# A change to a kernel

A Trainium2 kernel in raw Bass. Each change is traced through the code before it is run; then its result is given, and at the end why.

## The inputs

From the reference program:

~~~python
kernel_name = 'mk_adaln_d1_jaxref_r4_ee8f5a'
_drawn_inputs = setup_inputs
def setup_inputs(seed: int=0):
    np.random.seed(seed)
    _w = jnp.asarray
    def _L0_attn_setup():
        import jax, jax.numpy as jnp
        import numpy as np
        DIM = 256
        HEADS = 16
        HEAD_DIM = DIM // HEADS
        SCALE = float(HEAD_DIM ** (-0.25))
        ROPE_BASE = 10000.0
        def apply_rope(x):
            B, N, H, D = x.shape
            half = D // 2
            inv_freq = 1.0 / ROPE_BASE ** (jnp.arange(half, dtype=jnp.float32) / half)
            freqs = jnp.arange(N, dtype=jnp.float32)[:, None] * inv_freq[None, :]
            cos = jnp.cos(freqs)[None, :, None, :].astype(x.dtype)
            sin = jnp.sin(freqs)[None, :, None, :].astype(x.dtype)
            x1, x2 = (x[..., :half], x[..., half:])
            return jnp.concatenate([x1 * cos - x2 * sin, x1 * sin + x2 * cos], axis=-1)
        key = jax.random.key(seed)
        k1, k2, k3 = jax.random.split(key, 3)
        x = jax.random.normal(k1, (4, 1024, DIM), dtype=jnp.float32)
        w_qkv = jax.random.normal(k2, (DIM, 3 * DIM), dtype=jnp.float32) * 0.02
        w_out = jax.random.normal(k3, (DIM, DIM), dtype=jnp.float32) * 0.02
        return {'x': x, 'w_qkv': w_qkv, 'w_out': w_out}
    _L0_attn_in = _L0_attn_setup()
    def _L0_ffn_setup():
        import jax, jax.numpy as jnp
        import numpy as np
        B, S, D, H, E = (2, 512, 256, 1024, 8)
        key = jax.random.key(seed)
        k0, k1, k2, k3 = jax.random.split(key, 4)
        x = jax.random.normal(k0, (B, S, D), dtype=jnp.float32)
        router_w = jax.random.normal(k1, (E, D), dtype=jnp.float32) * 0.02
        w1 = jax.random.normal(k2, (E, D, H), dtype=jnp.float32) * 0.02
        w2 = jax.random.normal(k3, (E, H, D), dtype=jnp.float32) * 0.02
        return {'x': x, 'router_w': router_w, 'w1': w1, 'w2': w2}
    _L0_ffn_in = _L0_ffn_setup()
    _L0_c = _w((lambda *s: np.random.randn(*s).astype(np.float32) * 0.05)(8, 256))
    _L0_wmod = _w((lambda *s: np.random.randn(*s).astype(np.float32) * 0.05)(256, 6 * 256) * 256 ** (-0.5))
    _d = {'L0_attn_x': _L0_attn_in['x'], 'L0_attn_w_qkv': _L0_attn_in['w_qkv'], 'L0_attn_w_out': _L0_attn_in['w_out'], 'L0_ffn_router_w': _L0_ffn_in['router_w'], 'L0_ffn_w1': _L0_ffn_in['w1'], 'L0_ffn_w2': _L0_ffn_in['w2'], 'L0_c': _L0_c, 'L0_wmod': _L0_wmod}
    _x0 = _d['L0_attn_x']
    _d['L0_attn_x'] = jax.random.normal(jax.random.fold_in(jax.random.key(seed), 1), (8, 512, 256), dtype=_x0.dtype)
    del _x0
    return _d
def setup_inputs(seed=0):
    import zlib
    import numpy as np
    out = dict(_drawn_inputs(seed))
    spreads = {}
    factors = {'L0_attn_w_qkv': 8.0,
     'L0_attn_w_out': 8.0,
     'L0_ffn_router_w': 3.299,
     'L0_ffn_w1': 2.946,
     'L0_ffn_w2': 2.867,
     'L0_c': 2.839,
     'L0_wmod': 2.832}
    for name, (base, spread) in spreads.items():
        noise = np.random.default_rng([zlib.crc32(name.encode()), seed]).standard_normal(out[name].shape)
        drawn = base * np.exp(spread * noise) if base else spread * noise
        out[name] = jnp.asarray(drawn.astype(out[name].dtype))
    for name, factor in factors.items():
        out[name] = (out[name] * factor).astype(out[name].dtype)
    return out
~~~

## The kernel

This version passes the check below. Parts that the changes do not touch are left out, as marked.

~~~python
from contextlib import ExitStack
import numpy as np
import concourse.bass as bass
from concourse import mybir
ALU = mybir.AluOpType
ACT = mybir.ActivationFunctionType
AX_X = mybir.AxisListType.X
F32 = mybir.dt.float32
F16 = mybir.dt.float16
BF16 = mybir.dt.bfloat16
I32 = mybir.dt.int32
U32 = mybir.dt.uint32
P = 128
B, S, D = 8, 512, 256
NH, HD = 16, 16
E, H = 8, 1024
KT = D // P
MT = H // P
CPB = S // P
NC = B * CPB
# ... lines 21 to 24 left out
PIECE = 2 * EW // CPB
CUT = PIECE // 2
MAXB = (2 * T + E * (P - 1)) // P
# ... lines 28 to 36 left out
ORDER_PE = (("aT", 4), ("ear", 3), ("sc1", 3), ("pj", 4), ("hT", 0), ("h2T", 6), ("Tk", 2), ("pv0", 3), ("v", 0),
            ("Tq", 2), ("pv1", 3), ("lg", 6), ("state", 2), ("sc0", 2), ("qk", 0))
ORDER_DVE = (("st2", 5), ("st", 0), ("mv2", 5), ("mv", 0), ("ve", 0), ("f", 2), ("sl0", 3), ("nb", 0), ("rope", 1),
             ("stl", 3), ("x1", 4), ("hTe", 0), ("sl1", 3), ("wlo", 1), ("vlo", 0), ("den", 3), ("rec", 3), ("at", 3))
ORDER_POOL = (("rs", 0), ("shk", 2), ("slo", 2), ("wb", 4), ("R", 1), ("xm2", 5), ("h2", 5))
ORDER_ACT = (("exp", 2), ("sh0", 3), ("shq", 2), ("sth", 3), ("aTe", 4), ("xn", 0), ("sh1", 3), ("whi", 1),
             ("kTs", 2), ("xn2", 5), ("vhi", 0), ("h2Te", 6), ("qTs", 2), ("lge", 6))
ORDER_SP = (("ldx", 0), ("modg", 6), ("modb", 7), ("so", 6), ("ro", 6), ("ld", 0), ("modgb", 6), ("gb", 6))
OPENING_PE = {0: (("hT", 0), ("qk", 0), ("v", 0)), 1: (("hT", 0), ("mod1", 0), ("v", 0), ("qk", 0))}
OPENING_DVE = {0: (("st", 0), ("mv", 0), ("ve", 0), ("nb", 0), ("hTe", 0)),
               1: (("st", 0), ("mv", 0), ("ve", 0), ("nb", 0), ("rope", 1), ("vlo", 1), ("hTe", 0), ("wlo", 1), ("vlo", 0))}
OPENING_ACT = {0: (("xn", 0),), 1: (("xn", 0), ("vhi", 1), ("whi", 1), ("vhi", 0))}
CLOSING = 28
CLOSING_PE = (("aT", 24), ("ear", 25), ("sc1", 25), ("pv0", 25), ("Tk", 26), ("state", 26), ("pj", 24), ("Tq", 26),
    ("hT", 28), ("h2T", 22), ("pv1", 25), ("sc0", 26), ("lg", 22), ("v", 28), ("qk", 28), ("aT", 25), ("sc1", 26),
    ("ear", 26), ("pj", 25), ("state", 27), ("Tk", 27), ("hT", 29), ("h2T", 23), ("pv0", 26), ("Tq", 27), ("lg", 23),
    ("v", 29), ("pv1", 26), ("sc0", 27), ("qk", 29), ("aT", 26), ("ear", 27), ("sc1", 27), ("Tk", 28), ("state", 28),
    ("hT", 30), ("pj", 26), ("h2T", 24), ("Tq", 28), ("pv0", 27), ("lg", 24), ("pv1", 27), ("sc0", 28), ("v", 30),
    ("qk", 30), ("sc1", 28), ("aT", 27), ("Tk", 29), ("h2T", 25), ("ear", 28), ("state", 29), ("pv0", 28), ("Tq", 29),
    ("hT", 31), ("lg", 25), ("pj", 27), ("sc0", 29), ("pv1", 28), ("qk", 31), ("Tk", 30), ("sc1", 29), ("aT", 28),
    ("v", 31), ("ear", 29), ("pv0", 29), ("pj", 28), ("Tq", 30), ("pv1", 29), ("state", 30), ("sc0", 30), ("aT", 29),
    ("ear", 30), ("h2T", 26), ("pj", 29), ("sc1", 30), ("Tk", 31), ("lg", 26), ("pv0", 30), ("Tq", 31), ("pv1", 30),
    ("sc0", 31), ("state", 31), ("aT", 30), ("ear", 31), ("h2T", 27), ("sc1", 31), ("lg", 27), ("pv0", 31), ("pj", 30),
    ("pv1", 31), ("h2T", 28), ("aT", 31), ("lg", 28), ("pj", 31), ("h2T", 29), ("lg", 29), ("h2T", 30), ("lg", 30),
    ("h2T", 31), ("lg", 31))
CLOSING_DVE = (("f", 26), ("st2", 23), ("sl0", 25), ("st", 28), ("mv", 28), ("stl", 25), ("mv2", 23), ("st", 29),
    ("ve", 28), ("rope", 27), ("nb", 28), ("sl1", 25), ("x1", 24), ("mv", 29), ("hTe", 28), ("st2", 24), ("mv2", 24),
    ("den", 25), ("st", 30), ("rec", 25), ("ve", 29), ("at", 25), ("nb", 29), ("f", 27), ("sl0", 26), ("vlo", 28),
    ("rope", 28), ("stl", 26), ("sl1", 26), ("x1", 25), ("mv", 30), ("st2", 25), ("hTe", 29), ("mv2", 25), ("wlo", 27),
    ("ve", 30), ("f", 28), ("den", 26), ("rec", 26), ("vlo", 29), ("at", 26), ("stl", 27), ("nb", 30), ("sl0", 27),
    ("rope", 29), ("hTe", 30), ("x1", 26), ("sl1", 27), ("f", 29), ("st", 31), ("st2", 26), ("mv", 31), ("den", 27),
    ("rec", 27), ("mv2", 26), ("ve", 31), ("stl", 28), ("at", 27), ("sl0", 28), ("nb", 31), ("rope", 30), ("vlo", 30),
    ("sl1", 28), ("wlo", 28), ("f", 30), ("hTe", 31), ("x1", 27), ("den", 28), ("st2", 27), ("rec", 28), ("sl0", 29),
# ... lines 70 to 77 stand in the diff
    ("R", 29), ("xm2", 25), ("shk", 29), ("rs", 31), ("slo", 29), ("h2", 25), ("R", 30), ("shk", 30), ("wb", 26),
    ("slo", 30), ("xm2", 26), ("R", 31), ("wb", 27), ("rs", 32), ("wb", 28), ("shk", 31), ("h2", 26), ("slo", 31),
    ("xm2", 27), ("wb", 29), ("h2", 27), ("rs", 33), ("rs", 34), ("xm2", 28), ("h2", 28), ("wb", 30), ("xm2", 29),
    ("h2", 29), ("rs", 35), ("xm2", 30), ("h2", 30), ("rs", 36), ("xm2", 31), ("h2", 31), ("wb", 31))
CLOSING_ACT = (("exp", 26), ("sh0", 25), ("shq", 26), ("whi", 27), ("sth", 25), ("aTe", 24), ("sh1", 25), ("kTs", 26),
    ("xn", 28), ("xn2", 23), ("qTs", 26), ("h2Te", 22), ("exp", 27), ("lge", 22), ("sh0", 26), ("shq", 27),
    ("vhi", 28), ("sth", 26), ("xn", 29), ("aTe", 25), ("sh1", 26), ("xn2", 24), ("kTs", 27), ("h2Te", 23),
    ("exp", 28), ("qTs", 27), ("vhi", 29), ("sth", 27), ("lge", 23), ("shq", 28), ("sh0", 27), ("xn2", 25),
    ("whi", 28), ("aTe", 26), ("xn", 30), ("sh1", 27), ("kTs", 28), ("exp", 29), ("h2Te", 24), ("qTs", 28),
    ("sth", 28), ("shq", 29), ("lge", 24), ("sh0", 28), ("whi", 29), ("vhi", 30), ("xn", 31), ("xn2", 26), ("sh1", 28),
    ("kTs", 29), ("h2Te", 25), ("aTe", 27), ("exp", 30), ("qTs", 29), ("lge", 25), ("shq", 30), ("sth", 29),
    ("sh0", 29), ("sh1", 29), ("aTe", 28), ("vhi", 31), ("kTs", 30), ("exp", 31), ("qTs", 30), ("shq", 31),
    ("sh0", 30), ("aTe", 29), ("sth", 30), ("h2Te", 26), ("xn2", 27), ("sh1", 30), ("kTs", 31), ("qTs", 31),
    ("xn2", 28), ("sh0", 31), ("lge", 26), ("sth", 31), ("aTe", 30), ("h2Te", 27), ("sh1", 31), ("lge", 27),
    ("xn2", 29), ("whi", 30), ("h2Te", 28), ("aTe", 31), ("xn2", 30), ("lge", 28), ("h2Te", 29), ("whi", 31),
    ("xn2", 31), ("lge", 29), ("h2Te", 30), ("lge", 30), ("h2Te", 31), ("lge", 31))
CLOSING_SP = (("so", 22), ("ldx", 28), ("ldx", 29), ("so", 23), ("ro", 22), ("ldx", 30), ("ld", 28), ("ro", 23),
    ("so", 24), ("ldx", 31), ("ld", 29), ("modb", 24), ("ro", 24), ("so", 25), ("ld", 30), ("so", 26), ("gb", 22),
    ("gb", 23), ("modgb", 24), ("gb", 24), ("ro", 25), ("ro", 26), ("so", 27), ("gb", 25), ("gb", 26), ("ro", 27),
    ("gb", 27), ("ld", 31), ("so", 28), ("ro", 28), ("gb", 28), ("so", 29), ("ro", 29), ("so", 30), ("ro", 30),
    ("so", 31), ("gb", 29), ("ro", 31), ("gb", 30), ("gb", 31))
NORM2 = 5
BOTH_NORMS = ("ve", "rs", "nb")
LAG_C = 2
NOWHERE = 2 * T
OUT = -3e38
ROUND = 1.5 * 2 ** 23
HALF_DOWN = 0.5 - 0.5 / P
GB = 8
TG = 8
AHEAD = 5
SHARE_AHEAD = 1
SOON = 28
class At:
    def __init__(self, b, c, unroll):
        self.unroll, self.b, self.c = unroll, b + c // unroll, c % unroll
        self.n = self.b * unroll + self.c
        self.p = self.c % 2
        self.pairs = self.b * (unroll // 2) + self.c // 2
    def slot(self, count):
        return self.c % count, self.b * (self.unroll // count) + self.c // count
    def back(self, k):
        return At(self.b, self.c - k, self.unroll)
    def inside(self, count):
        return not isinstance(self.n, int) or 0 <= self.n < count
def wait(eng, sem, value, most=None):
    if isinstance(value, int):
        if most is not None:
# ... lines 126 to 129 left out
def adaln_block(nc, x, w_qkv, w_out, router_w, w1, w2, c_in, wmod, rope_cos, rope_sin, out):
    ctx = ExitStack()
    with ctx:
        def sb(name, shape, dt=F32):
            return ctx.enter_context(nc.sbuf_tensor(name, shape, dt))
# ... lines 135 to 143 left out
        share_d = nc.dram_tensor("shares", (T, E), F32, kind="Internal").ap()
        w1s = [[[sb(f"w1{part}_k{k}_{g}", [P, E * CUT], F16) for g in range(2)] for k in range(KT)]
               for part in ("hi", "lo")]
        w2s = [sb(f"w2_{j}", [P, E * 2 * CUT], F16) for j in range(MT // 2)]
        stage = sb("stage", [P, 2, PIECE])
        ident = sb("ident", [P, P])
        ident16 = sb("ident16", [P, P], F16)
        mask_row = sb("mask_row", [P, 2, P], BF16)
        later = sb("later", [P, 2, P // 2], BF16)
        upto = sb("upto", [P, P], F16)
        ones = sb("ones", [P, P], F16)
        minus_half = sb("minus_half", [P, 2])
        cos_t = sb("cos_t", [P, CPB, HD // 2])
        sin_t = sb("sin_t", [P, CPB, 2, HD // 2])
        wq = sb("wq", [P, KT, 3 * D])
        wo = sb("wo", [P, KT, D])
        rw32 = sb("rw32", [P, KT, E])
# ... lines 161 to 166 left out
        logits = sb("logits", [P, E, NC])
        xt = sb("xt", [P, 2 * CPB * D])
# ... lines 169 to 172 left out
        nb = sb("nb", [P, 2])
# ... lines 174 to 178 left out
        v16 = sb("v16", [P, CPB, 2, NH, VW], F16)
        qst = sb("qst", [P, NH, 4, HD], F16)
        kst = sb("kst", [P, NH, 4, HD], F16)
        qstT = sb("qstT", [P, 8 * P], F16)
        kstT = sb("kstT", [P, 8 * P], F16)
        amhi = sb("amhi", [P, 2, 2, 4 * P], F16)
        amlo = sb("amlo", [P, 2, 2, 4 * P], F16)
        state = sb("state", [P, 2, 2, NH * VW], F16)
        den = sb("den", [P, NH])
        attn = sb("attn", [P, D])
        aT = sb("aT", [P, D])
        x1 = sb("x1", [P, 2, D])
        h2 = sb("h2", [P, 2, D])
        h2T = sb("h2T", [P, D])
        places = sb("places", [P, P], F16)
        blocks = sb("blocks", [P, TB], F16)
        rev = sb("rev", [P, E, NC], F16)
        chunks_before = sb("chunks_before", [P, E // 2, NC + 1], F16)
        row_id = sb("row_id", [P, NC])
        id16 = sb("id16", [P, NC, 2], F16)
        small = feat[:, 0:8 * NC].rearrange("p (k i) -> p k i", k=8)
        slots = ra[:, 0:4 * NC].rearrange("p (u k i) -> p u k i", u=2, k=2)
        in_block, in_place = (ra[:, (4 + u) * NC:(5 + u) * NC].bitcast(F16) for u in range(2))
# ... lines 202 to 206 left out
        shares = w_q[:, 3 * D:3 * D + E * NC]
# ... lines 208 to 211 left out
        xg = [t[:, q * 2 * D:(q + 1) * 2 * D] for t in (xt, stage[:, :, :].rearrange("p q n -> p (q n)"))
# ... lines 213 to 220 left out
        yw = x1
        places_in = (am_flat.bitcast(F16), *(t[:, :, :, :].rearrange("p g o n -> p (g o n)") for t in (amhi, amlo)))
        blocks_in = (xt[:, :].bitcast(F16), rb[:, :].bitcast(F16))
# ... lines 224 to 226 left out
        def group_of(parts, g, n):
            for part in parts:
                if g < part.shape[1] // (n * TG):
                    return part[:, g * n * TG:(g + 1) * n * TG].rearrange("p (n t) -> p n t", t=TG)
                g -= part.shape[1] // (n * TG)
        def late(t, lo, n, rows=P):
            half = t.shape[1] // 2
            return t[:, half:2 * half].bitcast(F32)[0:rows, lo:lo + n]
        wmod_raw = [[late(w2s[(k * 3 + j) // 4], (k * 3 + j) % 4 * 512, 512) for j in range(3)] for k in range(KT)]
        rw_raw = late(w2s[2], 1280, D, E)
        c_raw = late(w2s[2], 1536, D, B)
        c_exp = late(w2s[2], 1792, KT * B).rearrange("p (k b) -> p k b", k=KT)
        mod_s = (late(w2s[3], 0, 4 * D, B), late(w1s[1][0][0], 0, 2 * D, B))
        iota_i = late(w2s[3], 1152, P).bitcast(I32)
        tile_i = late(w2s[3], 1280, NC).bitcast(I32)
        rev_i = late(w2s[3], 1344, E * NC).bitcast(I32)
        cT = late(w2s[3], 1312, KT * B).rearrange("p (k b) -> p k b", k=KT)
        gate_s = late(w1s[1][0][0], 512, 2 * D, B).rearrange("p (q n) -> p q n", q=2)
        gate_a = late(w1s[1][0][1], 0, 2 * D, B).rearrange("p (q n) -> p q n", q=2)
        gates = late(w1s[1][0][1], 2 * D, 2 * D, B).rearrange("p (q n) -> p q n", q=2)
# ... lines 247 to 254 stand in the diff
        odds = flat[:, 1280:1792].rearrange("p (k n) -> p k n", k=2)
        odds4 = odds.rearrange("p k (u n) -> p k u n", u=2)
        odd_sum = flat[:, 1792:2048].rearrange("p (k n) -> p k n", k=2)
        fits = mod_b[:, 0:E * TB].rearrange("p (e j) -> p e j", e=E)
        def counters(prefix, names):
            return {k: sem(prefix + k) for k in names.split()}
        a_ = counters("a_", "st mv ve rs nb xn hT hTe v vhi vlo qk rope R exp f shq shk slo Tq qTs Tk kTs"
                            " state sth stl ear sc0 sh0 sl0 sc1 sh1 sl1 pv0 pv1 den rec at aT aTe pj"
                            " wb x1 st2 mv2 xn2 xm2 h2 h2T h2Te lg lge whi wlo")
        s_x = [sem(f"s_x{c}") for c in range(CPB)]
        s_modb = sem("s_modb")
        s_modg = sem("s_modg")
# ... lines 267 to 279 left out
        c_ = counters("c_", "gi gs xh xl xT xTe hA hB lA lB sA sB gA gB glA glB y yl ys yw")
# ... lines 281 to 289 left out
        def x_slot(a):
            return xt[:, bass.ds((a.b % 2) * (CPB * D) + a.c * D, D)]
# ... lines 292 to 300 left out
        def closing_of(order, works):
            def steps():
                for name, n in order:
                    works[name](At(n // CPB, n % CPB, CPB))
            return steps
        def steps_a(step, order, after={}, closing=None):
            for n in range(CLOSING if closing else NC + max(lag for _, lag in order)):
                step(At(n // CPB, n % CPB, CPB))
# ... lines 309 to 331 left out
        def lg_ps(m):
            return h2_bank(m)[:, D:D + E]
# ... lines 334 to 338 left out
        marks = {}
# ... lines 340 to 346 left out
        def _(dve):
# ... lines 348 to 351 left out
            link(v.tensor_scalar(c_exp, c_exp, 1.0, None, ALU.add))
            link(v.reciprocal(c_exp, c_exp))
            link(v.tensor_tensor(cT, c_ps, c_exp, ALU.mult))
            marks["silu"] = link.n
            dve.wait_ge(s_pool, POOL_FIRST)
            def rest_of_modulation():
                dve.wait_ge(s_modr, 4)
                link(v.tensor_scalar(gate_s, gates, 0.0, 1e30, ALU.is_ge, ALU.mult))
                link(v.scalar_tensor_tensor(out=gate_a, in0=gate_s, scalar=-GATE_MIN, in1=gates,
                                            op0=ALU.add, op1=ALU.min))
                link(v.tensor_scalar(gate_s, gates, 0.0, -1e30, ALU.is_lt, ALU.mult))
                for q, k in enumerate(("ga", "gb")):
                    o = MOD[k]
                    link(v.scalar_tensor_tensor(out=mod_s[o // (4 * D)][:, o % (4 * D):o % (4 * D) + D],
                                                in0=gate_s[:, q, :], scalar=GATE_MIN, in1=gate_a[:, q, :],
                                                op0=ALU.add, op1=ALU.max))
                marks["mod"] = link.n
            def stats(src, k, done):
                v.bn_stats(st[:, k, :], src).then_inc(a_[done], 1)
            def mean_var(m, k, ready, done):
                wait(dve, a_[ready], m.n + 1)
                if m.n > CLOSING - k * NORM2:
                    wait(dve, a_["nb"], m.n + k * NORM2)
                v.bn_aggr(mv[:, k, :], st[:, k, :]).then_inc(a_[done], 1)
            def steadied(m):
                wait(dve, a_["mv"], m.n + 1, NC)
                wait(dve, a_["mv2"], m.n - NORM2 + 1)
                wait(dve, a_["rs"], m.n)
                v.tensor_scalar(var[:, :], mv[:, :, 1], LN_EPS, None, ALU.add).then_inc(a_["ve"], 1)
            def offset(m):
# ... lines 382 to 384 left out
                v.scalar_tensor_tensor(out=nb[:, :], in0=mv[:, :, 0], scalar=-1.0, in1=rstd[:, :],
                                       op0=ALU.mult, op1=ALU.mult).then_inc(a_["nb"], 1)
# ... lines 387 to 391 left out
            def first_modulation():
                dve.wait_ge(s_pe, PE_MOD_A)
                for q, add in enumerate((0.0, 1.0)):
                    n_ = slice(q * KT * B, (q + 1) * KT * B)
                    link(v.tensor_scalar(mod_t[:, n_], bank[1][:, n_], add, None, ALU.add))
            def h_modulated(m):
# ... lines 398 to 402 left out
                for k in range(KT):
                    last = v.tensor_scalar(hT[:, m.p, k * P:(k + 1) * P], bank[0][:, k * P:(k + 1) * P],
                                           mod_t[:, bass.ds((KT + k) * B + m.b, 1)], mod_t[:, bass.ds(k * B + m.b, 1)],
                                           ALU.mult, ALU.add)
# ... lines 407 to 411 left out
            def rope(m):
# ... lines 413 to 420 left out
                v.tensor_tensor(ra[:, :].rearrange("p (h d) -> p h d", d=half_d),
                                bank[1][:, :].rearrange("p (h d) -> p h d", d=half_d),
                                cos_t[:, m.c:m.c + 1, :].broadcast_to([P, 4 * NH, half_d]), ALU.mult)
                v.tensor_tensor(rb[:, :].rearrange("p (h o d) -> p h o d", o=2, d=half_d), qk[:, :, ::-1, :],
                                sin_t[:, m.c:m.c + 1, :, :].broadcast_to([P, 2 * NH, 2, half_d]), ALU.mult)\
                    .then_inc(a_["rope"], 1)
            def features(m):
                wait(dve, a_["exp"], m.n + 1)
                v.scalar_tensor_tensor(out=feat[:, :], in0=feat[:, :], scalar=1.0, in1=rb[:, :],
                                       op0=ALU.min, op1=ALU.add).then_inc(a_["f"], 1)
# ... lines 431 to 435 left out
            def state_low(m):
                if m.c == CPB - 1:
                    return
                wait(dve, a_["sth"], (CPB - 1) * m.b + m.c + 1)
# ... lines 440 to 442 left out
                last.then_inc(a_["stl"], 1)
            sums = bank[7][:, 0:NH * VW].rearrange("p (h w) -> p h w", w=VW)
            def denominator(m):
                wait(dve, a_["pv1"], m.n + 1)
                wait(dve, a_["at"], m.n)
                v.tensor_scalar(den[:, :], sums[:, :, HD], DEN_MIN, None, ALU.max).then_inc(a_["den"], 1)
            def reciprocal(m):
                wait(dve, a_["den"], m.n + 1)
                v.reciprocal(den[:, :], den[:, :]).then_inc(a_["rec"], 1)
            def quotient(m):
                wait(dve, a_["rec"], m.n + 1)
                wait(dve, a_["aT"], m.n)
                v.tensor_tensor(attn[:, :].rearrange("p (h d) -> p h d", d=HD), sums[:, :, 0:HD],
                                den[:, :].rearrange("p (h u) -> p h u", u=1).broadcast_to([P, NH, HD]),
                                ALU.mult).then_inc(a_["at"], 1)
            def residual(m):
                wait(dve, a_["pj"], m.n + 1)
                wait(dve, s_out[m.p], 16 * m.pairs)
                v.tensor_tensor(x1[:, m.p, :], bank[2][:, D:2 * D], x_slot(m), ALU.add).then_inc(a_["x1"], 1)
            def second_stats(m):
                wait(dve, a_["x1"], m.n + 1)
                if m.n > CLOSING - NORM2:
                    wait(dve, a_["mv2"], m.n)
                stats(x1[:, m.p, :], 1, "st2")
            def weights_low(m):
                wait(dve, a_["whi"], m.n + 1)
                for half in range(2):
# ... lines 470 to 517 stand in the diff
            dve.wait_ge(s_pe, PE_RANK)
            link(v.tensor_scalar(part, local[:, :, NC], 1.0 / P, HALF_DOWN, ALU.mult, ALU.add))
            link(v.tensor_scalar(nblk, part, ROUND, -ROUND, ALU.add, ALU.add))
            link(v.tensor_tensor_scan(nblk_c, ones_e, nblk, 0.0, ALU.mult, ALU.add))
            marks["nblk"] = link.n
            link(v.tensor_tensor(base, nblk_c, nblk, ALU.subtract))
            link(v.scalar_tensor_tensor(out=places_e, in0=each_i(base), scalar=float(P), in1=local[:, :, 0:NC],
                                        op0=ALU.mult, op1=ALU.add))
            link(v.tensor_tensor(places_e, places_e, chosen, ALU.mult))
            link(v.tensor_reduce(slots[:, 0, 0, :], over_e(places_e), AX_X, ALU.max))
            link(v.tensor_reduce(slots[:, 0, 1, :], over_e(places_e), AX_X, ALU.add))
            link(v.tensor_tensor(slots[:, 0, 1, :], slots[:, 0, 1, :], slots[:, 0, 0, :], ALU.subtract))
            def by_list(t):
                return t.rearrange("p (i k) -> p k i", k=2)
            link(v.tensor_scalar(slots[:, 1], slots[:, 0], 1.0 / P, -1.0 / P - HALF_DOWN, ALU.mult, ALU.add))
            link(v.tensor_scalar(by_list(in_block), slots[:, 1], ROUND, -ROUND, ALU.add, ALU.add))
            link(v.scalar_tensor_tensor(out=by_list(in_place), in0=by_list(in_block), scalar=-float(P), in1=slots[:, 0],
                                        op0=ALU.mult, op1=ALU.add))
            dve.wait_ge(s_pool, POOL_TWO)
            link(v.reciprocal(odd_sum[:, 1, 0:NC], odd_sum[:, 1, 0:NC]))
            marks["two"] = link.n
            dve.wait_ge(s_gb, 16 * NC)
            dve.wait_ge(s_act, ACT_TILES)
            def spread(t, g, n):
                return t[:, g * TG:(g + 1) * TG].rearrange("p (u t) -> p u t", u=1).broadcast_to([P, n, TG])
            def block_tiles(g):
                v.tensor_tensor(group_of(blocks_in, g, TB), blocks_by_tile, spread(in_block, g, TB), ALU.is_equal)\
# ... lines 545 to 548 left out
            for g_ in range(groups):
                v.tensor_tensor(group_of(places_in, g_, P), places_by_tile, spread(in_place, g_, P), ALU.is_equal)
# ... lines 551 to 553 left out
                v.tensor_tensor(group_of(blocks_in, g_, TB), group_of(blocks_in, g_, TB), spread(id_flat, g_, TB),
                                ALU.mult).then_inc(b_["tile"], 1)
# ... lines 556 to 558 left out
            link(v.tensor_scalar(upper, table, 0.0, -1.0, ALU.is_gt, ALU.mult))
            link(v.scalar_tensor_tensor(out=index[:, :, 0], in0=table, scalar=float(T // 2), in1=upper,
                                        op0=ALU.add, op1=ALU.add))
# ... lines 562 to 564 left out
            link(v.scalar_tensor_tensor(out=index[:, :, 1], in0=index[:, :, 0], scalar=float(E), in1=e_row[:, :],
                                        op0=ALU.mult, op1=ALU.add))
# ... lines 567 to 576 left out
            for c in range(UC - 2, -1, -1):
                link(v.scalar_tensor_tensor(out=digits, in0=digits, scalar=float(E), in1=eight[:, :, c],
                                            op0=ALU.mult, op1=ALU.add))
            G = TB // UC
            link(v.tensor_copy(block_e[:, 0:G], digits))
            marks["block_e"] = link.n
            rows = index[:, :, 0]
            nobody, chunk_i = feat[:, TB:2 * TB].bitcast(I32), feat[:, 2 * TB:3 * TB].bitcast(I32)
            link(v.tensor_scalar(nobody, table, 0.0, float(NOWHERE), ALU.is_equal, ALU.mult))
            link(v.tensor_scalar(chunk_i, rows, NC - 1, 7, ALU.bitwise_and, ALU.logical_shift_left))
            link(v.tensor_scalar(sidx[:, :], rows, 5, None, ALU.logical_shift_right))
            link(v.tensor_tensor(sidx[:, :], sidx[:, :], chunk_i, ALU.add))
            link(v.tensor_tensor(sidx[:, :], sidx[:, :], nobody, ALU.add))
# ... lines 590 to 595 left out
            v.tensor_copy(x16[:, 0, :], bank[0][:, 0:D].bitcast(F16)).then_inc(c_["xTe"], 1)
            row_low(At(0, 1, UC))
            def step_c(a):
                m = a.back(2)
                if m.inside(MAXB):
                    wait(dve, c_["yl"], m.n + 1)
                    v.tensor_tensor(y_sum, bank[1 + m.p][:, 0:D], y_low, ALU.add).then_inc(c_["ys"], 1)
# ... lines 603 to 607 left out
                if m.inside(MAXB):
                    wait(dve, c_["ys"], m.n + 1)
                    wait(dve, s_h[q], 16 * (m.slot(GB)[1] + 1))
                    v.scalar_tensor_tensor(out=yw[:, m.p, :], in0=y_sum, scalar=share[:, q:q + 1],
                                           in1=xg[q][:, D:2 * D], op0=ALU.mult, op1=ALU.mult)\
                        .then_inc(c_["yw"], 1)
                m = a.back(-1)
                if m.inside(MAXB):
                    wait(dve, c_["xT"], m.n + 1)
                    wait(dve, c_["hB"], m.n - 1)
                    v.tensor_copy(x16[:, m.p, :], bank[7 * m.p][:, 0:D].bitcast(F16)).then_inc(c_["xTe"], 1)
                if a.back(-2).inside(MAXB):
                    row_low(a.back(-2))
                if a.inside(MAXB):
                    for g, ready, done in ((0, "lA", "sA"), (1, "lB", "sB")):
                        wait(dve, c_[ready], a.n + 1)
                        dst = g32[:, a.p, g * 512:g * 512 + 512]
                        v.tensor_tensor(four(dst), quarters(g)[:, :, 0, :], four(h_low[g]), ALU.add)\
# ... lines 626 to 634 left out
        def _(pool):
# ... lines 636 to 690 left out
            def root(m):
                wait(pool, a_["ve"], m.n + 1)
                wait(pool, a_["nb"], m.n)
# ... lines 694 to 702 left out
            def first_gated_weights():
                pool.wait_ge(s_modg, 32)
                pool.wait_ge(s_ld["wo"], 16)
                g.tensor_tensor(wo_b[:, 0:KT * D].rearrange("p (k n) -> p k n", k=KT), wo[:, :, :],
                                mod_g[:, 0:D].rearrange("p (u n) -> p u n", u=1).broadcast_to([P, KT, D]), ALU.mult)\
                    .then_inc(a_["wb"], CPB)
            def gated_weights(m):
                if m.back(-CPB + m.c).inside(NC):
# ... lines 711 to 713 left out
                    k, lo = m.c // KT, m.c % KT * P
                    into = ((m.b + 1) % 2)
                    g.tensor_tensor(wo_b[:, bass.ds(into * (KT * D) + k * D + lo, P)], wo[:, k, lo:lo + P],
                                    mod_g[:, bass.ds(into * D + lo, P)], ALU.mult).then_inc(a_["wb"], 1)
            def stack_k(m):
# ... lines 719 to 721 left out
                if prev.inside(NC) and prev.c < CPB - 1:
                    wait(pool, a_["state"], (CPB - 1) * prev.b + prev.c + 1)
                f = feat[:, :].rearrange("p (q h u d) -> p q h u d", q=2, h=NH, u=1)
                g.tensor_copy(kst[:, :, 0:2, :], f[:, 1].broadcast_to([P, NH, 2, HD])).then_inc(a_["shk"], 1)
            def stack_low(m):
# ... lines 727 to 731 left out
                g.tensor_tensor(kst[:, :, 2:4, :], f[:, 1].broadcast_to([P, NH, 2, HD]), kst[:, :, 0:2, :],
                                ALU.subtract).then_inc(a_["slo"], 1)
            def rotated(m):
                wait(pool, a_["rope"], m.n + 1)
                g.tensor_tensor(ra[:, :], ra[:, :], rb[:, :], ALU.add).then_inc(a_["R"], 1)
# ... lines 737 to 748 left out
            pool.wait_ge(s_dve, marks["m1"])
# ... lines 750 to 752 left out
            pool.wait_ge(s_dve, marks["chosen"])
# ... lines 754 to 762 left out
            pool.wait_ge(s_dve, marks["two"])
# ... lines 764 to 767 left out
            pool.wait_ge(s_dve, marks["nblk"])
# ... lines 769 to 800 left out
            def step_c(a):
# ... lines 802 to 807 left out
                if m.inside(MAXB):
                    wait(pool, c_["yw"], m.n + 1)
                    wait(pool, s_sc, 16 * m.n)
                    g.indirect_dma_start(out_rows, bass.IndirectOffsetOnAxis(ap=si[:, m.c % GB:m.c % GB + 1], axis=0),
                                         yw[:, m.p, :], None, bounds_check=T - 1, oob_is_err=False,
                                         compute_op=ALU.add).then_inc(s_sc, 16)
# ... lines 814 to 816 left out
        def _(act):
# ... lines 818 to 823 left out
            def normalised(m, k, dst, src, ready, done):
                wait(act, a_["nb"], ready)
# ... lines 826 to 834 left out
            def earlier_done(m):
                prev = m.back(1)
                if prev.inside(NC) and prev.c > 0:
                    wait(act, a_["ear"], (CPB - 1) * prev.b + prev.c)
            def v_high(m):
                wait(act, a_["v"], m.n + 1)
                wait(act, a_["pv1"], m.n - CPB + 1)
                copy(v16[:, m.c, 0, :, 0:HD], bank[2][:, 0:D].rearrange("p (h d) -> p h d", d=HD))\
                    .then_inc(a_["vhi"], 1)
            def relu_exp(m):
                wait(act, a_["R"], m.n + 1)
                wait(act, a_["slo"], m.n)
                v.activation(rb[:, :], ra[:, :], ACT.Relu)
                v.activation(feat[:, :], ra[:, :], ACT.Exp).then_inc(a_["exp"], 1)
            def stack_q(m):
# ... lines 850 to 852 left out
                copy(qst[:, :, 0:3:2, :], f[:, 0].broadcast_to([P, NH, 2, HD])).then_inc(a_["shq"], 1)
            def q_copy(m):
# ... lines 855 to 857 left out
                copy(qstT[:, :], bank[3][:, :].bitcast(F16)).then_inc(a_["qTs"], 1)
            def k_copy(m):
                wait(act, a_["Tk"], m.n + 1)
                wait(act, a_["sc1"], m.n)
                copy(kstT[:, :], bank[3][:, :].bitcast(F16)).then_inc(a_["kTs"], 1)
# ... lines 863 to 866 left out
            def state_high(m):
                if m.c == CPB - 1:
                    return
                wait(act, a_["state"], (CPB - 1) * m.b + m.c + 1)
# ... lines 871 to 877 left out
            def h2_copy(m):
                wait(act, a_["h2T"], m.n + 1)
                wait(act, a_["lg"], m.n)
                copy(h2T[:, :], h2_bank(m)[:, 0:D]).then_inc(a_["h2Te"], 1)
            def logits_out(m):
                wait(act, a_["lg"], m.n + 1)
                copy(logits[:, :, bass.ds(m.n, 1)], lg_ps(m).rearrange("p (e u) -> p e u", u=1)).then_inc(a_["lge"], 1)
            def rows_of_modulation():
# ... lines 886 to 891 left out
                copy(rw32[:, :, :], bank[7][:, 0:KT * E].rearrange("p (k e) -> p k e", k=KT)).then_inc(s_modr, 1)
# ... lines 893 to 905 left out
            for dst, src, n in ((places_by_tile, places, P), (blocks_by_tile, blocks, TB)):
                copy(dst, src[:, :].rearrange("p (n u) -> p n u", u=1).broadcast_to([P, n, TG])).then_inc(s_act, 1)
            act.wait_ge(s_pool, marks["shifted"])
# ... lines 909 to 941 left out
        def _(pe):
# ... lines 943 to 962 left out
            pe.wait_ge(s_dve, marks["silu"])
# ... lines 964 to 984 left out
            def scores(m, g):
                if g == 0:
                    wait(pe, a_["qTs"], m.n + 1)
                    wait(pe, a_["kTs"], m.n + 1)
                    wait(pe, a_["sl1"], m.n)
                    if isinstance(m.n, int) and m.n == 0:
                        pe.wait_ge(s_modr, 4)
                else:
                    wait(pe, a_["sl0"], m.n + 1)
# ... lines 994 to 1009 left out
            def earlier(m):
# ... lines 1011 to 1013 left out
                wait(pe, a_["at"], m.n)
                wait(pe, a_["stl"], (CPB - 1) * m.b + m.c)
# ... lines 1016 to 1021 left out
            def attend(m, g):
                wait(pe, a_[f"sl{g}"], m.n + 1)
                if g == 0:
                    wait(pe, a_["vlo"], m.n + 1)
                    wait(pe, a_["at"], m.n)
                for h_ in range(HG * g, HG * g + HG):
                    o = bank[7][:, h_ * VW:(h_ + 1) * VW]
                    q = slice(h_ // 2 % 4 * P, (h_ // 2 % 4 + 1) * P)
                    hi, lo = amhi[:, g, h_ % 2, q], amlo[:, g, h_ % 2, q]
# ... lines 1031 to 1056 left out
            def v_product(m):
# ... lines 1058 to 1061 left out
                product(bank[2][:, 0:D], hT[:, m.p, :], w_qkv_k, slice(2 * D, 3 * D)).then_inc(a_["v"], 1)
            def qk_product(m):
# ... lines 1064 to 1067 left out
                product(bank[1][:, :], hT[:, m.p, :], w_qkv_k, slice(0, 2 * D)).then_inc(a_["qk"], 1)
            def q_transpose(m):
                wait(pe, a_["slo"], m.n + 1)
                bank_free(m, ("kTs", 0), ("qTs", -1))
                transpose_parts(bank[3], flat4(qst[:, :, :, :]), 8).then_inc(a_["Tq"], 1)
            def k_transpose(m):
                wait(pe, a_["slo"], m.n + 1)
                bank_free(m, ("qTs", -1), ("kTs", -1))
                transpose_parts(bank[3], flat4(kst[:, :, :, :]), 8).then_inc(a_["Tk"], 1)
            def state_product(m):
                if m.c == CPB - 1:
                    return
                wait(pe, a_["slo"], m.n + 1)
                wait(pe, a_["vlo"], m.n + 1)
                wait(pe, a_["stl"], (CPB - 1) * m.b + m.c)
# ... lines 1083 to 1090 left out
            def a_transpose(m):
                wait(pe, a_["at"], m.n + 1)
                bank_free(m, ("hTe", 3), ("aTe", -1))
                transpose_rows(bank[0][:, D:2 * D], attn).then_inc(a_["aT"], 1)
            def projection(m):
                wait(pe, a_["aTe"], m.n + 1)
                if m.c == 0:
                    wait(pe, a_["wb"], m.n + CPB)
                bank_free(m, ("vlo", 3), ("x1", -1))
                lo = (m.b % 2) * (KT * D)
                product(bank[2][:, D:2 * D], aT[:, :], [wo_b[:, bass.ds(lo + k * D, D)] for k in range(KT)], slice(0, D))\
                    .then_inc(a_["pj"], 1)
            def h2_transpose(m):
# ... lines 1104 to 1109 left out
                else:
                    wait(pe, a_["lge"], m.n - 1)
                transpose_rows(h2_bank(m)[:, 0:D], h2[:, m.p, :]).then_inc(a_["h2T"], 1)
            def router(m):
# ... lines 1114 to 1118 left out
                last.then_inc(a_["lg"], 1)
# ... lines 1120 to 1127 left out
            pe.wait_ge(s_dve, marks["chosen"])
# ... lines 1129 to 1152 left out
            pe.wait_ge(a_["wlo"], NC)
            pe.wait_ge(s_dve, marks["block_e"])
# ... lines 1155 to 1158 left out
            def step_c(a):
# ... lines 1160 to 1164 left out
                if a.inside(MAXB):
                    e = expert[a.n]
                    wait(pe, c_["xTe"], a.n + 1)
                    for mt in range(MT):
# ... lines 1169 to 1172 left out
                        for k in range(KT):
                            w_ = bass.ds(e * CUT + q * P, P)
                            both = x16[:, a.p, :].rearrange("p (q n) -> p q n", q=2)[:, :, k * P:(k + 1) * P]
# ... lines 1176 to 1201 left out
        def _(sp):
            def load_x(a):
                wait(sp, a_["x1"], a.n - 2 * CPB + 1)
                if isinstance(a.n, int):
                    wait(sp, a_["st"], a.n - CPB + 1)
                sp.dma_start(x_slot(a), x_rows[bass.ds(a.n * P, P), :]).then_inc(s_x[a.c], 16)
            def load_mod(dst, b, lo, n, done):
                sp.dma_start(dst[:, bass.ds((b % 2) * n * D, n * D)], mod_d[bass.ds(b, 1), lo * D:(lo + n) * D]
                             .broadcast_to([P, n * D])).then_inc(done, 16)
# ... lines 1211 to 1214 left out
            def next_gate(m):
                if m.c == 0 and m.back(-2 * CPB).inside(NC):
                    wait(sp, a_["wb"], m.n + CPB + 1)
                    load_mod(mod_g, m.b + 2, 2, 1, s_modg)
            def next_gate_rows(m):
                if m.c == 0 and m.back(-CPB).inside(NC):
                    wait(sp, s_gb, 16 * CPB * m.b)
                    load_mod(mod_gb, m.b + 1, 5, 1, s_modgb)
            def load_piece(a):
                wait(sp, a_["wlo"], a.n - 1)
# ... lines 1225 to 1252 left out
            def rest_of_modulation():
                sp.wait_ge(s_dve, marks["mod"])
# ... lines 1255 to 1267 left out
            def store_out(m):
                wait(sp, a_["x1"], m.n + 1)
                sp.dma_start(out_rows[bass.ds(m.n * P, P), :], x1[:, m.p, :]).then_inc(s_out[m.p], 16)
# ... lines 1271 to 1281 left out
            sp.wait_ge(s_pool, marks["shares"])
# ... lines 1283 to 1306 left out
~~~

## The check

Each version is built for the chip and then run in the instruction-level simulator with its race detector on. The run must end, and the outputs must be finite and agree with the reference within bounds. A version can fail by a data race, a semaphore race, a deadlock, NaN or inf, wrong values, a read of memory that it has not written, or a refusal by the build. The simulator fills memory that was never written with NaN and refuses most reads of bytes that still belong to an earlier tile.

## Change 1, to the kernel above

~~~diff
--- before.py
+++ after.py
@@ -70,8 +70,8 @@
     ("at", 28), ("rope", 31), ("mv2", 27), ("stl", 29), ("vlo", 31), ("ve", 32), ("sl1", 29), ("x1", 28), ("f", 31),
     ("den", 29), ("st2", 28), ("nb", 32), ("rec", 29), ("at", 29), ("mv2", 28), ("sl0", 30), ("stl", 30), ("wlo", 29),
     ("sl1", 30), ("ve", 33), ("nb", 33), ("den", 30), ("x1", 29), ("st2", 29), ("rec", 30), ("mv2", 29), ("ve", 34),
-    ("at", 30), ("sl0", 31), ("stl", 31), ("nb", 34), ("sl1", 31), ("x1", 30), ("st2", 30), ("mv2", 30), ("den", 31),
-    ("ve", 35), ("rec", 31), ("at", 31), ("nb", 35), ("wlo", 30), ("x1", 31), ("st2", 31), ("mv2", 31), ("ve", 36),
+    ("at", 30), ("largest", 0), ("sl0", 31), ("stl", 31), ("nb", 34), ("sl1", 31), ("first", 0), ("x1", 30), ("st2", 30), ("mv2", 30), ("den", 31),
+    ("ve", 35), ("rec", 31), ("at", 31), ("nb", 35), ("wlo", 30), ("second", 0), ("x1", 31), ("st2", 31), ("mv2", 31), ("ve", 36),
     ("nb", 36), ("wlo", 31))
 CLOSING_POOL = (("shk", 26), ("slo", 26), ("rs", 28), ("R", 27), ("xm2", 23), ("h2", 23), ("rs", 29), ("shk", 27),
     ("slo", 27), ("R", 28), ("wb", 24), ("xm2", 24), ("wb", 25), ("rs", 30), ("shk", 28), ("slo", 28), ("h2", 24),
@@ -247,8 +247,8 @@
         flat = stage[:, :, :].rearrange("p q n -> p (q n)")
         def by_expert(t):
             return t.rearrange("p (e i) -> p e i", e=E)
-        masked, places_e = (by_expert(flat[:, 256 * k:256 * (k + 1)]) for k in range(2))
-        halves16 = flat[:, 512:1024].bitcast(F16)
+        masked, places_e = by_expert(xt[:, 0:E * NC]), by_expert(flat[:, 256:512])
+        halves16 = xt[:, E * NC:3 * E * NC].bitcast(F16)
         ranked, first, second, chosen = (by_expert(halves16[:, 256 * k:256 * (k + 1)]) for k in range(4))
         chosen_flat = halves16[:, 768:1024]
         totals = flat[:, 1024:1152].bitcast(F16).rearrange("p (k n) -> p k n", k=2)
@@ -470,48 +470,64 @@
                     last = v.scalar_tensor_tensor(out=piece(m, 1, half), in0=staged(m, half), scalar=WS,
                                                   in1=piece(m, 0, half), op0=ALU.mult, op1=ALU.subtract)
                 last.then_inc(a_["wlo"], 1)
+            ec = [E, NC]
+            def over_e(t):
+                return t.rearrange("p e i -> p i e")
+            m1, m2 = small[:, 0, :], small[:, 1, :]
+            best = small[:, 2, :].bitcast(F16)[:, 0:NC]
+            lg = logits[:, :, :]
+            def largest(c_, vals, m_, oh):
+                if oh is second:
+                    link(v.scalar_tensor_tensor(out=masked[:, :, c_], in0=first[:, :, c_], scalar=OUT, in1=lg[:, :, c_],
+                                                op0=ALU.mult, op1=ALU.add))
+                link(v.tensor_reduce(m_[:, c_], over_e(vals[:, :, c_]), AX_X, ALU.max))
+                if oh is first:
+                    marks["m1"] = link.n
+            def equal_to(c_, vals, m_, oh, parts=(0, 1)):
+                def each(r):
+                    n = c_.stop - c_.start
+                    return r[:, c_].rearrange("p (u i) -> p u i", u=1).broadcast_to([P, E, n])
+                if 0 in parts:
+                    link(v.tensor_tensor(ranked[:, :, c_], vals[:, :, c_], each(m_), ALU.is_equal))
+                if 1 in parts:
+                    link(v.tensor_tensor(ranked[:, :, c_], ranked[:, :, c_], rev[:, :, c_], ALU.mult))
+                    link(v.tensor_reduce(best[:, c_], over_e(ranked[:, :, c_]), AX_X, ALU.max))
+                    link(v.tensor_tensor(oh[:, :, c_], ranked[:, :, c_], each(best), ALU.is_equal))
+            def both(c_):
+                link(v.tensor_tensor(chosen[:, :, c_], first[:, :, c_], second[:, :, c_], ALU.add))
+            soon, rest = slice(0, SOON), slice(SOON, NC)
+            def soon_largest(m):
+                dve.wait_ge(a_["slo"], NC)
+                dve.wait_ge(a_["x1"], NC - CPB)
+                dve.wait_ge(a_["lge"], SOON)
+                largest(soon, lg, m1, first)
+                equal_to(soon, lg, m1, first, (0,))
+            def soon_first(m):
+                equal_to(soon, lg, m1, first, (1,))
+            def soon_second(m):
+                largest(soon, masked, m2, second)
             works = {
                 "st": first_stats, "mv": lambda m: mean_var(m, 0, "st", "mv"),
                 "ve": steadied, "nb": offset, "hTe": h_modulated, "vlo": v_low,
                 "rope": rope, "f": features, "sl0": lambda m: scores_low(m, 0), "sl1": lambda m: scores_low(m, 1),
                 "stl": state_low, "den": denominator, "rec": reciprocal, "at": quotient, "x1": residual,
                 "st2": second_stats, "mv2": lambda m: mean_var(m, 1, "st2", "mv2"),
-                "wlo": weights_low}
+                "wlo": weights_low,
+                "largest": soon_largest, "first": soon_first, "second": soon_second}
             steps_a(steps_of(ORDER_DVE, works, OPENING_DVE), ORDER_DVE, {2: rest_of_modulation},
                     closing_of(CLOSING_DVE, works))
-            ec = [E, NC]
-            def over_e(t):
-                return t.rearrange("p e i -> p i e")
             def each_i(r):
                 return r.rearrange("p (e u) -> p e u", u=1).broadcast_to([P] + ec)
-            m1, m2 = small[:, 0, :], small[:, 1, :]
-            best = small[:, 2, :].bitcast(F16)[:, 0:NC]
             part, nblk, nblk_c, base = (small[:, k, 0:E] for k in range(3, 7))
             ones_e = small[:, 7, 0:E]
-            lg = logits[:, :, :]
-            def top_two(lo, hi):
-                c_ = slice(lo, hi)
-                shape = [P, E, hi - lo]
-                def each(r):
-                    return r[:, c_].rearrange("p (u i) -> p u i", u=1).broadcast_to(shape)
-                link(v.tensor_reduce(m1[:, c_], over_e(lg[:, :, c_]), AX_X, ALU.max))
-                marks["m1"] = link.n
-                for vals, m_, oh in ((lg, m1, first), (masked, m2, second)):
-                    if oh is second:
-                        link(v.scalar_tensor_tensor(out=masked[:, :, c_], in0=first[:, :, c_], scalar=OUT,
-                                                    in1=lg[:, :, c_], op0=ALU.mult, op1=ALU.add))
-                        link(v.tensor_reduce(m_[:, c_], over_e(vals[:, :, c_]), AX_X, ALU.max))
-                    link(v.tensor_tensor(ranked[:, :, c_], vals[:, :, c_], each(m_), ALU.is_equal))
-                    link(v.tensor_tensor(ranked[:, :, c_], ranked[:, :, c_], rev[:, :, c_], ALU.mult))
-                    link(v.tensor_reduce(best[:, c_], over_e(ranked[:, :, c_]), AX_X, ALU.max))
-                    link(v.tensor_tensor(oh[:, :, c_], ranked[:, :, c_], each(best), ALU.is_equal))
-                link(v.tensor_tensor(chosen[:, :, c_], first[:, :, c_], second[:, :, c_], ALU.add))
+            equal_to(soon, masked, m2, second)
+            both(soon)
             dve.wait_ge(a_["wlo"], NC)
-            dve.wait_ge(a_["slo"], NC)
-            dve.wait_ge(a_["lge"], SOON)
-            top_two(0, SOON)
             dve.wait_ge(a_["lge"], NC)
-            top_two(SOON, NC)
+            for vals, m_, oh in ((lg, m1, first), (masked, m2, second)):
+                largest(rest, vals, m_, oh)
+                equal_to(rest, vals, m_, oh)
+            both(rest)
             marks["chosen"] = link.n
             link(v.memset(ones_e, 1.0))
             local = bank[1][:, 0:E * (NC + 1)].rearrange("p (e i) -> p e i", e=E)
~~~

### Trace

1. The hunks, in order.
 - Hunk 1: `CLOSING_DVE` gains `("largest", 0)` between `("at", 30)` and `("sl0", 31)`, `("first", 0)` between `("sl1", 31)` and `("x1", 30)`, and `("second", 0)` between `("wlo", 30)` and `("x1", 31)`.
 - Hunk 2: `masked` moves from `flat[:, 0:256]` to `xt[:, 0:256]`, and `halves16` (`ranked`, `first`, `second`, `chosen`) moves from `flat[:, 512:1024]` to `xt[:, 256:768]`. `places_e` stays at `flat[:, 256:512]`.
 - Hunk 3: `top_two` is split into `largest`, `equal_to` and `both`. `soon_largest` waits on `a_["slo"]` 32, `a_["x1"]` 28 and `a_["lge"]` 28. The tail finishes the first 28 chunks, then waits on `wlo` and `lge` 32 and does the rest. The buffers touched are `small` (in `feat`), `logits`, `rev` and `xt`.

2. The move into `xt`. `x_slot` gives column `(b % 2) * 1024 + c * 256`. Columns 0:768 are the slots of b = 6, c = 0, 1, 2, which are chunks 24, 25 and 26. The last batch, b = 7, uses columns 1024:2048. Does anything still read chunks 24 to 26? Their last printed reader is `residual`, which increments `a_["x1"]`, and `dve.wait_ge(a_["x1"], NC - CPB)` asks for 28, so the `x1` of chunks 0 to 27 is complete. No load for b = 8 exists. The overlap closes on that wait.

3. Does the freed `stage` range matter? In the old code `masked` sat in `stage`, and `dve.wait_ge(a_["wlo"], NC)` came first because `weights_low` reads `staged(m, half)`. The early work now writes only `xt` and `feat`, so moving that wait later exposes nothing in `stage`. `places_e` is still written after it.

4. `small` is `feat[:, 0:256]`, so `m1`, `m2` and `best` overwrite features. The final writers and readers of chunk 31 are `exp`, `f`, `shq`, `shk` and `slo`. `("f", 31)` stands before `("largest", 0)` in the DVE list. `slo` of chunk 31 reads `f[:, 1]`, and the wait for 32 on `a_["slo"]` covers it. The top of `stack_low` and its possible wait for `shq` are left out, so the `shq` reader cannot be closed from print. Can `slo` reach 32 while DVE stands at `largest`? It needs `rope` 31 and `f` 31, both issued earlier on DVE, and `R`, `shk` and `slo` of chunk 31 on the Pool. Nothing printed there asks for a later DVE step.

5. The `x1` wait when DVE reaches `largest`: `("x1", 27)`, `("x1", 28)` and `("x1", 29)` all stand earlier in the list, so the value reaches 30. It is met.

6. Now `dve.wait_ge(a_["lge"], SOON)` with SOON = 28. `logits_out` adds 1 per chunk, so 28 needs `("lge", 27)`. In the old code this wait stood after the whole closing list, with `sl0`, `sl1`, `at` and `x1` of chunk 31 all issued. Now it stands before `("sl0", 31)`. Does chunk 27's logit depend on anything after that point on DVE?

7. The producer chain. `logits_out` for m = 27 does `wait(act, a_["lg"], m.n + 1)`, which is 28. `a_["lg"]` reaches 28 only by `router` for chunk 27 on the tensor engine. The closing list there reads `("aT", 30), ("ear", 31), ("h2T", 27), ("sc1", 31), ("lg", 27), ("pv0", 31)`. So `("lg", 27)` is issued after `("sc1", 31)` on the same queue.

8. What `("sc1", 31)` waits for: it is `scores(m, 1)` with m.n = 31, and the else branch gives `wait(pe, a_["sl0"], m.n + 1)`, which is 32. A wait on the tensor queue holds the instructions behind it. The skill page on the PSUM lets TensorE pull only weight loads ahead, while matmuls start in program order, so `lg` 27 cannot pass the wait.

9. The value of `a_["sl0"]` with DVE at `largest`. The closing entries before it are `sl0` for 25 (the first), 26, 27, 28, 29 and 30. The main loop runs n = 0 to 27 with lag 3, giving chunks 0 to 24. That makes 31 chunks. The body of `scores_low` is left out, but the printed users ask for `m.n + 1`, which is one increment per chunk. The value is 31, and 32 comes only with `("sl0", 31)`, the entry just after `("largest", 0)`.

10. Is the tensor list really at `sc1` 31 only after this? Its earlier `sc1` entries are 25 to 30, and `sc1` 31 appears once. `lg` 27 also appears once, after it. The closing lists are walked in order by `for name, n in order: works[name](...)`, and `steps_a` runs the loop to CLOSING = 28 and then the closing list, so the order is fixed. `router` lags by 6 in the main loop and reaches only chunk 21 there, so chunk 27 is not issued in any other place.

11. The cycle: DVE at `largest` waits for `lge` 28; that needs ACT `lge` 27, then `lg` 28, then the tensor engine past `sc1` 31, then `sl0` 32, then DVE past `largest`. A second path agrees: ACT lists `("sh1", 31)` before `("lge", 27)`, and `sh1` 31 presumably needs `sc1` 31; its lines are left out and are not required.

12. Could the wait be met by other increments? `a_["lge"]` is touched only by `logits_out` in the printed lines. `a_["sl0"]` comes from the DVE work. Neither has a substitute.

13. The remaining places. `("first", 0)` and `("second", 0)` call `link` on data written by the same engine under the link chain. In `soon_first` the second half of `equal_to` reads `ranked`, written in `soon_largest`. `marks["m1"]` is set twice and the later one, from `rest`, holds, so the Pool waits for the full maximum. `ec`, `over_e` and `lg` are defined before their use. The operands are SBUF reads by VectorE in legal forms, with `rest` 4 chunks wide. None of these fails earlier.

14. Weighing: the `shq` question on `feat` is at most possible and rests on left-out lines. The cycle of step 11 is certain on every schedule, since each link is an in-order queue with a printed wait. The forecast is that the run stops with DVE holding on `lge` and the tensor engine on `sl0`, a deadlock.

Verdict before the run: it deadlocks (chance of passing: 3 in 100).

### Result

The version deadlocked.

~~~text
DeadlockException: Deadlock detected!
simulate(): machine quiescent with 33 timeline(s) still parked — deadlock:
  core 0 I-13237: parked on SemWait { wait: SyncWait { sync_type: semaphore, id: 129, ant_name: Some("a_sl0"), wait_mode: sem_ge_imm, wait_value: Some(32), wait_reg: None }, receive_overhead_ns: 29 }
  core 0 I-1672: parked on SemWait { wait: SyncWait { sync_type: semaphore, id: 151, ant_name: Some("a_lge"), wait_mode: sem_ge_imm, wait_value: Some(28), wait_reg: None }, receive_overhead_ns: 7 }
  core 0 I-25908: parked on SemWait { wait: SyncWait { sync_type: semaphore, id: 147, ant_name: Some("a_h2"), wait_mode: sem_ge_imm, w
~~~

## Trying a fix

Step 11 found this cycle. The DVE holds on `a_lge` for 28 at `largest`, while the tensor engine holds in `sc1` 31 on `a_sl0` for 32, the increment listed after `largest`. The `a_h2` line is cut before its value. The early placement of `("largest", 0)` is the fault.

~~~diff
--- before.py
+++ after.py
@@ -71,5 +71,5 @@
     ("den", 29), ("st2", 28), ("nb", 32), ("rec", 29), ("at", 29), ("mv2", 28), ("sl0", 30), ("stl", 30), ("wlo", 29),
     ("sl1", 30), ("ve", 33), ("nb", 33), ("den", 30), ("x1", 29), ("st2", 29), ("rec", 30), ("mv2", 29), ("ve", 34),
-    ("at", 30), ("largest", 0), ("sl0", 31), ("stl", 31), ("nb", 34), ("sl1", 31), ("first", 0), ("x1", 30), ("st2", 30), ("mv2", 30), ("den", 31),
+    ("at", 30), ("sl0", 31), ("stl", 31), ("nb", 34), ("sl1", 31), ("x1", 30), ("largest", 0), ("st2", 30), ("mv2", 30), ("first", 0), ("den", 31),
     ("ve", 35), ("rec", 31), ("at", 31), ("nb", 35), ("wlo", 30), ("second", 0), ("x1", 31), ("st2", 31), ("mv2", 31), ("ve", 36),
     ("nb", 36), ("wlo", 31))
~~~

At `("x1", 30)` the DVE has waited for `pj` 30, which the tensor engine issues after `lg` 27, so `lge` 28 no longer needs a later DVE step. ACT lists `shq` 31 before `lge` 27, so the same wait also covers that reader of `feat`. The remaining risk is the new home in `xt`: left-out readers on the Pool or the tensor engine may still use it when `blocks_in` is written. Chance of passing: 80 in 100.

The patched version passed the check.

The run confirms that the cycle is gone; the patched version was not run on a chip. The patch cures the fault and keeps all 28 early chunks. It puts `largest` behind `sl0` 31, `sl1` 31 and `x1` 30 in the DVE list, which is later than the printed cycle asks, since that cycle ends at `("sl0", 31)`. The forecast's worry about readers of `xt` rested on left-out lines, and the run reported no race there.

## Why change 1 failed

A wait placed in an in-order queue must not need a step which that same queue issues later. The order comes from the code's lists and from the Trainium skill's page "PSUM — Partial Sum Buffer": ScalarE and VectorE queues are strict FIFO, and matmuls keep program order. A chip would therefore hang too (not run). Before the change the `lge` wait stood after the whole closing list, which protected it.

The trace in hindsight. The forecast was right, and steps 7 to 9 decided it. Step 9 took one `sl0` increment per chunk from the users' waits, since `scores_low` is left out. Step 11 guessed that `sh1` 31 needs `sc1` 31 and did not rest on it.

Two side remarks were wrong. Step 4 said that the `shq` reader of `feat` cannot be closed from print, and step 14 repeated the doubt. It can be closed: `CLOSING_ACT` puts `("shq", 31)` before `("lge", 27)` on the in-order ScalarE queue, and the first write to `small` comes after the `lge` wait. The patched version ran without a reported race. Step 13 said that `first` and `second` work on data written by the same engine, but `soon_first` also reads `rev`, which the Pool writes, and `soon_second` also reads `lg`, which ScalarE writes in `logits_out`; in `soon_largest` the `slo` wait covers `rev` and the `lge` wait covers those chunks of `lg`.

To carry over. When a wait is moved earlier in an in-order queue, follow its count back to the producing entry and check that neither that entry nor anything ahead of it on its queue needs, directly or through other engines, a step the waiting engine issues later; here the place of one entry in `CLOSING_DVE` decided it.
